# A change to a kernel

A Trainium2 kernel in raw Bass. Each change is traced through the code before it is run; then its result is given, and at the end why.

## The inputs

From the reference program:

~~~python
kernel_name = 'mk_macaron_d1_jaxref_r8_1ec511'
~~~

The reference program's inputs, by name, type and shape:

~~~text
L0_attn_x: float32 [2, 512, 512]
L0_attn_norm_w: float32 [512]
L0_attn_in_proj_w: float32 [18560, 512]
L0_attn_conv_w: float32 [10240, 4]
L0_attn_conv_b: float32 [10240]
L0_attn_dt_bias: float32 [128]
L0_attn_A_log: float32 [128]
L0_attn_Dp: float32 [128]
L0_attn_gnorm_w: float32 [8192]
L0_attn_out_proj_w: float32 [512, 8192]
L0_ffn_A: float32 [8, 16, 512]
L0_ffn_B: float32 [8, 512, 16]
L0_ffn_Wr: float32 [8, 512]
L0_ffn_br: float32 [8]
~~~

## The kernel

This version passes the check below. Parts that the changes do not touch are left out, as marked.

~~~python
from contextlib import ExitStack
import concourse.bass as bass
from concourse import mybir
F32 = mybir.dt.float32
F32R = mybir.dt.float32r
ALU = mybir.AluOpType
ACT = mybir.ActivationFunctionType
AX = mybir.AxisListType
LN_EPS = 1e-5
RMS_EPS = 1e-5
EXP_FLOOR = -128.0
def macaron(nc, x, norm_w, in_proj_w, conv_w, conv_b, dt_bias, A_log, Dp, gnorm_w, out_proj_w,
            ffn_A, ffn_B, ffn_Wr, ffn_br, out):
    P = 128
    NB, S, DM = x.shape
    T = NB * S
    NCH = S // P
# ... lines 18 to 20 left out
    DI = out_proj_w.shape[1]
    HP = DI // H
    CD, TAPS = conv_w.shape
    N = P
    G = (CD - DI) // (2 * N)
    TILES = DI // P
    TPG = TILES // G
    CT_ALL = CD // P
# ... lines 29 to 39 left out
    last_d = nc.dram_tensor("chunk_decay", [2 * NB, H], F32, kind="Internal").ap()
    with ExitStack() as ctx:
        sem = lambda name: ctx.enter_context(nc.semaphore(name))
        ps = lambda name, dt=F32: ctx.enter_context(nc.psum_tensor(name, [P, 2, 512], dt))
        size = nc.sbuf_usable_end - nc.sbuf_base - 160
        ctx.enter_context(nc.sbuf_tensor("arena", [P, size // 4], F32))
# ... lines 46 to 60 left out
        YG, yg_at = put("yg", [P, TPG, T], F32)
        YS, _ = put("yg_split", [P, 2, 2, 4, P], F32R)
        WOh, wo_at = put("wo_hi", [P, TPG, DM], F32R)
        WOl, _ = put("wo_lo", [P, TPG, DM], F32R)
# ... lines 65 to 70 left out
        sg, _ = put("silu_gate", [P, T], F32)
        HC, _ = put("hid_dt", [P, NT, P], F32)
        XD, xd_at = put("hid_dt_decay", [P, NB, NCH - 1, P], F32)
        ST, _ = put("states", [P, NB, NCH - 1, P], F32, at=xd_at)
        CSB, csb_at = put("cs_rows", [P, NT, P], F32)
        LM, lm_at = put("scores", [P, 2, NB, NCH, P], F32)
        WTbc = put("wt_bc", [P, 2, 2, KD, P], F32R, at=lm_at)[0]
        E, _ = put("decay_in", [P, NB, NCH, P], F32)
# ... lines 79 to 87 left out
        EL, _ = put("chunk_decays", [P, NB, 2, H], F32)
        SQ, _ = put("sum_sq", [P, T], F32)
        YQ, _ = put("yg_squared", [P, T], F32)
        ident, _ = put("ident", [P, P], F32)
        causal, _ = put("causal", [P, P], F32)
        cw, _ = put("conv_w", [P, CT_ALL, TAPS], F32)
        cb, _ = put("conv_b", [P, CT_ALL], F32)
        Dc, _ = put("D_col", [P, TILES], F32)
        gw, _ = put("gnorm_col", [P, TILES], F32)
# ... lines 97 to 101 left out
        rg, _ = put("rms_factor", [P, NT], F32)
# ... lines 103 to 113 left out
        MX = (Mixture("_first", yg_at, TPG * T * 4), Mixture("_second", ht_at, 2 * KD * T * 4))
# ... lines 115 to 134 left out
        cwr, _ = put("conv_w_rows", [CT_ALL, P * TAPS], F32, at=at); at += P * TAPS * 4
        cbr, _ = put("conv_b_rows", [CT_ALL, P], F32, at=at); at += P * 4
        gwr, _ = put("gnorm_rows", [TILES, P], F32, at=at); at += P * 4
        Drow, _ = put("D_rows", [P, H], F32, at=at); at += H * 4
        assert at <= wo_at + TPG * DM * 4
        at = wo_at + TPG * DM * 4
# ... lines 141 to 147 left out
        assert at <= wo_at + 2 * TPG * DM * 4
        psR, psP, psX, psD = ps("psR"), ps("psP"), ps("psX"), ps("psD")
        BANKS = {"R": psR, "P": psP, "X": psX, "D": psD}
        def family(tag):
            return ({b: [sem(f"{tag}_full_{b}{i}") for i in range(2)] for b in BANKS},
                    {b: [sem(f"{tag}_free_{b}{i}") for i in range(2)] for b in BANKS})
        o_full, o_free = family("once")
        t_full, t_free = o_full, o_free
        l_full, l_free = family("tail")
        PT = {"R": (1, 1), "P": (3, 3), "X": (3, 2), "D": (1, 1)}
        PL = {"R": (1, 2), "P": (2, 2), "X": (1, 1), "D": (5, 5)}
        Y0, XD0, YS0 = 4, 1, 1
        x_in = [sem(f"x_in{i}") for i in range(2)]; nw_in = sem("norm_w_in"); tab_in = sem("tables_in")
        ffw_in = sem("ffn_weights_in")
        rawh_in = sem("raw_hid_in"); rawg_in = sem("raw_gate_in"); rawo_in = sem("raw_out_in")
        rawb_in = sem("raw_b_in"); rawc_in = sem("raw_c_in")
        cs_in = sem("cs_rows_in"); last_in = sem("chunk_decay_in")
        scratch_out = sem("scratch_written"); y_out = sem("result_written")
        ident_ok = sem("identity_made"); const_ok = sem("constants_made"); pool_link = sem("pool_step")
        dve_link = sem("vector_step")
        ln_var = sem("ln_variance"); ln_fac = sem("ln_factor_made")
        xh_ok = sem("normed_made"); smx_in = sem("score_logits_made"); smx_exp = sem("score_exp_made")
        ls_ok = sem("low_scored_made"); xn_sq = sem("xn_squares_summed")
        h_ok = sem("h_made"); xr_ok = sem("residual_and_normed_added"); h_hi = sem("h_hi_made")
        wd_hi = sem("wt_dt_hi_made"); a_exp = sem("A_exp_made"); dt_act = sem("dt_scalar_step")
        cs_ok = sem("running_sums_made"); tok_ok = sem("dt_made")
        wth_hi = sem("wt_hid_hi_made"); wtg_hi = sem("wt_gate_hi_made"); wtb_hi = sem("wt_bc_hi_made")
        wo_hi = sem("wo_hi_made")
        tap_ok = sem("hid_tap_made"); conv_st = sem("hid_conv_step"); hid_ok = sem("hid_made")
        btap_ok = sem("bc_tap_made"); bconv_st = sem("bc_conv_step"); bc_ok = sem("bc_made")
        dif_ok = sem("exponents_made"); e_ok = sem("decay_in_made"); exp_ok = sem("decay_exp_made")
# ... lines 179 to 185 stand in the diff
            def group(g, last):
                tile(TPG * g, 0, g, first=True, end=False, last=False)
                with e.Fori(1, TPG - 1) as s:
                    tile(TPG * g + s, s, g, first=False, end=False, last=False)
                tile(TPG * g + TPG - 1, TPG - 1, g, first=False, end=not last, last=last)
                tail(g, last)
            with e.Fori(0, G - 1) as g:
                group(g, False)
            group(G - 1, True)
        def apart(e):
            e.nop(nofuse=True)
        ONCE = {}
        seen = {(b, i): 0 for b in BANKS for i in range(2)}
        def use(name, b, i):
            ONCE[name] = (b, i, seen[b, i])
            seen[b, i] += 1
        def ffn_weight_uses(f):
            use(f"A{f}", "R", 0); use(f"Wr{f}", "R", 1); use(f"B{f}", "P", 0)
        def ffn_uses(f):
            for k in range(NT):
                use(f"xT{f}{k}", "R", k % 2); use(f"low{f}{k}", "P", k % 2)
            for i in range(2):
                use(f"lsT{f}{i}", "X", i)
            for k in range(NT):
                use(f"ffn{f}{k}", "D", k % 2)
        use("WdT", "D", 1); use("bcW0", "X", 0); use("bcW1", "X", 1); use("tables", "D", 0)
# ... lines 212 to 216 left out
        for i in range(2):
            use(f"dt{i}", "P", i); use(f"bc0{i}", "D", i); use(f"bc1{i}", "X", i)
# ... lines 219 to 224 left out
        for i in range(2):
            use(f"CB{i}", "D", i); use(f"Bt{i}", "X", i)
        before_loop = dict(seen)
        BASE = {b: [seen[b, i] for i in range(2)] for b in BANKS}
        for b, i in seen:
            seen[b, i] += PT[b][i] * TILES - (2 if b == "P" else 0)
# ... lines 231 to 245 left out
        def bank(name):
            b, i, _ = ONCE[name]
            return BANKS[b][:, i, :]
# ... lines 249 to 255 left out
        def rows(e, dst, first, s):
            e.dma_start(dst[:].rearrange("p a d -> p (a d)"),
                         in_proj_w[bass.ds(first, P), :]).then_inc(s, 16)
        @block.sync
        def _(sp):
            def out_cols(t):
                sp.dma_start(raw_o[:], outw_d[:, :, bass.ds(t * P, P)]).then_inc(rawo_in, 16)
            def cs_rows(head):
                sp.dma_start(CSB[:].rearrange("p c i -> p (c i)"), cs_d[bass.ds(head, 1)].to_broadcast([P, T])
# ... lines 265 to 292 left out
            for b in range(NB):
                for c in range(2):
                    k = b * NCH + c + 1
                    sp.dma_start(last_d[2 * b + c].rearrange("(h a) -> h a", a=1),
                                 dtS[6][:, k:k + 1]).then_inc(scratch_out, 16)
            sp.wait_ge(scratch_out, 16 * (1 + 2 * NB))
            sp.wait_ge(h_ok, NT)
            cs_rows(0)
            sp.dma_start(EL[:].rearrange("p b c h -> p (b c h)"),
                         last_d.rearrange("(a k) h -> a (k h)", a=1).to_broadcast([P, 2 * NB * H])).then_inc(last_in, 16)
# ... lines 303 to 308 left out
            def tile(t, s, g, first, end, last):
                def next_head(h):
                    sp.wait_ge(dif_ok, 4 * t + 2 * h + 2)
                    apart(sp)
                    sp.wait_ge(e_ok, 2 * t + h + 1)
                    apart(sp)
# ... lines 315 to 318 left out
                sp.wait_ge(t_full["X"][0], BASE["X"][0] + 3 * t + 1)
                out_cols(t + 1)
                next_head(1)
                sp.wait_ge(t_full["P"][0], BASE["P"][0] + 3 * t + 3)
                rows(sp, raw_h, HID0 + (t + 3) * P, rawh_in)
                sp.wait_ge(t_full["P"][1], BASE["P"][1] + 3 * t + 3)
                rows(sp, raw_g, (t + 2) * P, rawg_in)
            def tail(g, last):
                if last:
                    sp.wait_ge(t_full["X"][1], BASE["X"][1] + PT["X"][1] * TILES)
                    load_mixture(sp, 1)
                    return
                sp.wait_ge(l_full["D"][1], 5 * g + 3)
                apart(sp)
                sp.wait_ge(l_full["X"][1], g + 1)
# ... lines 334 to 341 left out
        def _(pe):
            def transposes(name, blocks, out_ap=None):
                ready(pe, name)
                dst = bank(name) if out_ap is None else out_ap
# ... lines 346 to 358 left out
            def cb(psum, i):
                for c in range(NCH):
                    k = (i * NCH + c) * P
# ... lines 362 to 364 left out
            def b_tok(psum, i):
                for c in range(NCH):
                    k = (i * NCH + c) * P
# ... lines 368 to 377 left out
            def ffn(f):
                m = MX[f]
                for k in range(NT + 1):
# ... lines 381 to 383 left out
                    if k:
# ... lines 385 to 389 left out
                        for a in range(KD):
                            last = pe.matmul(bank(f"low{f}{j}")[:, 0:HR + FH], m.TT[:, j % 2, a], m.AT[:, a],
# ... lines 392 to 395 left out
                for k in range(NT):
# ... lines 397 to 403 left out
                    pe.matmul(bank(f"ffn{f}{k}"), LST[:, k], BTm[:], start=True, stop=True
                              ).then_inc(o_full["D"][k % 2], 1)
            def first_weights():
# ... lines 407 to 413 left out
                for rows in [cwr[:, k::TAPS] for k in range(TAPS)] + [cbr[:], gwr[:]]:
# ... lines 415 to 417 left out
                mm.then_inc(o_full["D"][0], 1)
# ... lines 419 to 428 left out
            def first(name, wt, b):
                ready(pe, name)
                i = ONCE[name]
                project(bank(name), wt, b).then_inc(o_full[i[0]][i[1]], 1)
            freed(pe, "WdT")
            freed(pe, "bcW0")
            for b in range(NB):
                for k in range(NCH * b, NCH * (b + 1)):
# ... lines 437 to 440 left out
            for b in range(NB):
                first(f"bc1{b}", WTf[1], b)
            freed(pe, "hW0")
            for b in range(NB):
# ... lines 445 to 452 left out
            for i in range(2):
                pe.wait_ge(bc_ok, 4)
                ready(pe, f"CB{i}")
                cb(bank(f"CB{i}"), i).then_inc(o_full["D"][i], 1)
                ready(pe, f"Bt{i}")
                b_tok(bank(f"Bt{i}"), i).then_inc(o_full["X"][i], 1)
# ... lines 459 to 461 left out
            def tile(t, s, g, first, end, last):
                def fill(b, i, k):
                    pe.wait_ge(t_free[b][i], BASE[b][i] + PT[b][i] * t + k)
                for b in range(NB):
                    pe.wait_ge(hid_ok, 2 * t + b + 1)
                    fill("R", b, 0)
                    for c in range(NCH):
                        k = (b * NCH + c) * P
# ... lines 470 to 481 left out
                fill("X", 0, 0)
                for a in range(KD):
                    mm = pe.transpose(psX[:, 0, a * P:(a + 1) * P], raw_o[:, a], ident[:])
                mm.then_inc(t_full["X"][0], 1)
# ... lines 486 to 489 left out
                for b in (1, 0):
                    pe.wait_ge(xd_ok, XD0 + 2 * t + b + 1)
                    fill("X", b, 1 - b)
                    for c in range(NCH - 1):
                        mm = pe.matmul(psX[:, b, c * P:(c + 1) * P], BTok[:, b * NCH + c], XD[:, b, c],
                                       start=True, stop=True)
                    mm.then_inc(t_full["X"][b], 1)
# ... lines 497 to 499 left out
                for b in range(NB):
                    fill("D", b, 0)
                    for h in range(2):
                        pe.wait_ge(m_ok[h], 2 * t + b + 1)
                    for c in range(NCH):
                        for h in range(2):
                            rows = slice(h * HP, (h + 1) * HP)
                            mm = pe.matmul(psD[rows, b, c * P:(c + 1) * P], HC[:, b * NCH + c, rows],
                                           LM[:, h, b, c], start=True, stop=True)
                    mm.then_inc(t_full["D"][b], 1)
# ... lines 510 to 523 left out
                for b in range(NB):
                    fill("X", b, 2 - b)
                    if b == 0:
                        fill("X", 1, 1)
                    for c in range(NCH - 1):
                        k = (b * NCH + c + 1) * P
                        mm = pe.matmul(psX[:, b, c * P:(c + 1) * P], ST[:, b, c], CT[:, k:k + P],
                                       start=True, stop=True)
                    mm.then_inc(t_full["X"][b], 1)
            def tail(g, last):
                def ended(b, i):
                    pe.wait_ge(t_free[b][i], BASE[b][i] + PT[b][i] * TPG * (g + 1) - (2 if last and b == "P" else 0))
                def d_use(m):
                    return m // 2 + (1 if m >= 4 and not last else 0)
                def share(m, hf):
                    if hf == 0:
                        if m < 2:
                            ended("D", m)
                        else:
                            pe.wait_ge(l_free["D"][m % 2], 5 * g + d_use(m))
                    pe.wait_ge(ys_ok, YS0 + 2 * NT * g + 2 * m + hf + 1)
                    n = 0
                    for j in range(4):
                        kt = 4 * hf + j
                        for y, w in ((YS[:, hf, 0, j], WOh), (YS[:, hf, 0, j], WOl), (YS[:, hf, 1, j], WOh)):
                            mm = pe.matmul(psD[:, m % 2], y, w[:, kt], start=(hf == 0 and n == 0),
                                           stop=(hf == 1 and n == 11))
                            n += 1
                    mm.then_inc(l_full["D"][m % 2] if hf else ys_used, 1)
                def b_or_c(q, b):
                    if q == 0:
                        if b == 0:
                            pe.wait_ge(l_free["R"][0], g + 1)
                        ended("P", b)
                    else:
                        if b == 0:
                            pe.wait_ge(l_free["R"][1], 2 * g + 1)
                        pe.wait_ge(l_free["P"][b], 2 * g + 1)
                    project(psP[:, b], WTbc[:, q], b).then_inc(l_full["P"][b], 1)
# ... lines 563 to 569 stand in the diff
                ended("X", 0)
                share(0, 0)
                if last:
                    share(0, 1)
                    squares()
                else:
                    for b in range(NB):
                        b_or_c(0, b)
                    share(0, 1)
                    b_or_c(1, 0)
                    squares()
                    b_or_c(1, 1)
                for m in range(1, NT):
                    if m == 4 and not last:
                        pe.wait_ge(bc_ok, 4 * (g + 2))
                        pe.wait_ge(l_free["D"][0], 5 * g + 2)
                        cb(psD[:, 0], 0).then_inc(l_full["D"][0], 1)
                        for i in range(2):
                            ended("X", i)
                            b_tok(psX[:, i], i).then_inc(l_full["X"][i], 1)
                        pe.wait_ge(l_free["D"][1], 5 * g + 2)
                        cb(psD[:, 1], 1).then_inc(l_full["D"][1], 1)
# ... lines 592 to 596 left out
                if not last:
                    for b, i in (("X", 0), ("X", 1), ("P", 0), ("P", 1), ("R", 0), ("R", 1)):
                        pe.wait_ge(l_free[b][i], PL[b][i] * (g + 1))
            every(pe, tile, tail)
            pe.wait_ge(l_free["D"][0], 5 * (G - 1) + 4)
            pe.wait_ge(l_free["D"][1], 5 * (G - 1) + 4)
            ffn(1)
        @block.scalar
        def _(act):
            def tap(dst, src, ct, looped=False):
                if looped:
                    apart(act)
                return act.activation(dst, src, ACT.Identity, scale=cw[:, bass.ds(ct, 1), TAPS - 1],
                                      bias=cb[:, bass.ds(ct, 1)])
# ... lines 611 to 614 left out
            def ffn_weights(f):
                m = MX[f]
                full(act, f"A{f}")
                act.activation(m.AT[:, :, 0:HR], bank(f"A{f}").rearrange("p (a c) -> p a c", a=KD), ACT.Copy
                               ).then_inc(free_sem(f"A{f}"), 1)
                full(act, f"Wr{f}")
                act.activation(m.AT[:, :, HR:], bank(f"Wr{f}")[:, 0:KD * FH].rearrange("p (a c) -> p a c", a=KD),
                               ACT.Copy).then_inc(free_sem(f"Wr{f}"), 1)
                full(act, f"B{f}")
                act.activation(BTm[:], bank(f"B{f}"), ACT.Copy).then_inc(free_sem(f"B{f}"), 1)
            def hi(name, wt, made):
                full(act, name)
                act.activation(flat(wt[:, 0]), bank(name), ACT.Copy).then_inc(made, 1)
            def ffn(f):
# ... lines 629 to 631 left out
                for k in range(NT):
# ... lines 633 to 635 left out
                    act.activation(flat(MX[f].TT[:, k % 2]), bank(f"xT{f}{k}"), ACT.Copy
# ... lines 637 to 644 left out
                for i in range(2):
                    full(act, f"lsT{f}{i}")
                    act.activation(flat(LST[:, 4 * i:4 * i + 4]), bank(f"lsT{f}{i}"),
# ... lines 648 to 659 left out
            for k in range(NT):
                full(act, f"hT{k}")
                act.activation(HTh[:, :, k * P:(k + 1) * P], bank(f"hT{k}").rearrange("p (a c) -> p a c", a=KD),
                               ACT.Copy).then_inc(h_hi, 1)
            act.wait_ge(tab_in, 16 * 6)
            freed(act, "tables")
# ... lines 666 to 672 left out
            def first_taps(q, b):
                full(act, f"bc{q}{b}")
                bc_taps(q, b, bank(f"bc{q}{b}"), TILES + G * q, False)
            first_taps(0, 0)
            for b in range(NB):
# ... lines 678 to 685 left out
            for b in range(NB):
# ... lines 687 to 693 left out
            for b in range(NB):
                full(act, f"h{b}")
                tap(hidT[:, b * S:(b + 1) * S], bank(f"h{b}"), 0).then_inc(tap_ok, 1)
            for name, dst in (("dttok", dtk), ("cstok", ctk), ("dctok", dck)):
                for i in range(2):
                    full(act, f"{name}{i}")
                    act.activation(dst[:, 4 * i:4 * i + 4], bank(f"{name}{i}").rearrange("p (c h) -> p c h", c=4),
                                   ACT.Copy).then_inc(free_sem(f"{name}{i}"), 1)
            for q in range(2):
                for b in range(NB):
                    freed(act, f"bc{q}{b}")
                    bc_silu(q, b)
            for b in range(NB):
# ... lines 707 to 710 left out
            act.wait_ge(scratch_out, 16 * (1 + 2 * NB))
            def share_hi(g, m, hf, last):
                if m and hf == 0:
                    act.wait_ge(ys_used, NT * g + m)
                if m and hf == 1:
                    k = (m - 1) // 2 + (1 if m - 1 >= 4 and not last else 0)
                    act.wait_ge(l_full["D"][(m - 1) % 2], 5 * g + k + 1)
                act.activation(YS[:, hf, 0], YG[:, 4 * hf:4 * hf + 4, m * P:(m + 1) * P], ACT.Copy
                               ).then_inc(ys_hi, 1)
            def tile(t, s, g, first, end, last):
                act.wait_ge(hid_ok, 2 * t + 2)
                act.wait_ge(ys_ok, YS0 + 2 * NT * g)
                apart(act)
                act.activation(YG[:, bass.ds(s, 1), :].rearrange("p a t -> p (a t)"), hidT[:], ACT.Copy,
                               scale=Dc[:, bass.ds(t, 1)]).then_inc(dh_ok, 1)
                def tap_next(b):
                    if not last:
                        act.wait_ge(dh_ok, t + 1)
                        act.wait_ge(t_full["R"][b], BASE["R"][b] + t + 1)
                        act.wait_ge(t_full["P"][b], BASE["P"][b] + 3 * t + 1)
                        tap(hidT[:, b * S:(b + 1) * S], psP[:, b], t + 1, True).then_inc(tap_ok, 1)
                def decay_exp(h, b):
                    act.wait_ge(dif_ok, 4 * t + 2 * h + b + 1)
# ... lines 734 to 740 stand in the diff
                gk = 0 if last else 1
                def gate(b):
                    act.wait_ge(t_full["P"][b], BASE["P"][b] + 3 * t + gk + 1)
                    act.activation(sg[:, b * S:(b + 1) * S], psP[:, b], ACT.Silu).then_inc(t_free["P"][b], 1)
                decay_exp(0, 0)
                tap_next(0)
                act.wait_ge(t_full["X"][0], BASE["X"][0] + 3 * t + 1)
                apart(act)
                act.activation(WOh[:, bass.ds(s, 1), :].rearrange("p a t -> p (a t)"), psX[:, 0], ACT.Copy,
                               scale=gw[:, bass.ds(t, 1)]).then_inc(wo_hi, 1)
                decay_in(0)
                tap_next(1)
                decay_exp(0, 1)
                decay_in(1)
                decay_exp(1, 0)
# ... lines 756 to 762 stand in the diff
                    for b in range(NB):
                        act.wait_ge(t_free["P"][b], BASE["P"][b] + 3 * t + 1)
                        act.activation(hidT[:, b * S:(b + 1) * S], hidT[:, b * S:(b + 1) * S], ACT.Silu
                                       ).then_inc(hid_ok, 1)
                if not last:
                    act.wait_ge(t_full["P"][0], BASE["P"][0] + 3 * t + 3)
                    act.activation(flat(WTh[:, 0]), psP[:, 0], ACT.Copy).then_inc(wth_hi, 1)
                    act.wait_ge(t_full["P"][1], BASE["P"][1] + 3 * t + 3)
                    act.activation(flat(WTg[:, 0]), psP[:, 1], ACT.Copy).then_inc(wtg_hi, 1)
            def tail(g, last):
                def taps(q, b):
                    act.wait_ge(l_full["P"][b], 2 * g + q + 1)
                    bc_taps(q, b, psP[:, b], TILES + G * q + g + 1, True)
                def silus(q):
                    for b in range(NB):
                        act.wait_ge(l_free["P"][b], 2 * g + q + 1)
                        bc_silu(q, b)
                if not last:
                    act.wait_ge(t_full["D"][1], BASE["D"][1] + TPG * (g + 1))
# ... lines 782 to 788 stand in the diff
                share_hi(g, 1, 0, last)
                if not last:
                    taps(0, 1)
                    act.wait_ge(t_full["X"][1], BASE["X"][1] + 2 * TPG * (g + 1))
                    taps(1, 0)
                share_hi(g, 1, 1, last)
                if not last:
                    taps(1, 1)
                if not last:
                    silus(0)
                    silus(1)
                for m in range(2, NT):
                    share_hi(g, m, 0, last)
                    share_hi(g, m, 1, last)
                    if m == 4 and last:
# ... lines 804 to 809 stand in the diff
            def link(ins):
                steps[0] += 1
                ins.then_inc(dve_link, 1)
                dve.wait_ge(dve_link, steps[0])
            def stats(k):
                return dve.bn_stats(bst[:, k], XR[:, k])
            def variance(i):
                h4 = slice(4 * i, 4 * i + 4)
                for k in range(4 * i, 4 * i + 4):
                    last = dve.bn_aggr(bag[:, k], bst[:, k])
                link(last)
                dve.tensor_scalar(rv[:, h4], bag[:, h4, 1], LN_EPS, None, ALU.add).then_inc(ln_var, 1)
            def normed(n, i):
                dve.wait_ge(ln_fac, (0, 2, 6)[n] + i + 1)
                for k in range(4 * i, 4 * i + 4):
                    dve.tensor_scalar(MX[n // 2].XH[:, k], XR[:, k], bag[:, k, 0:1], rs[:, k:k + 1], ALU.subtract,
                                      ALU.mult).then_inc(xh_ok, 1)
            def split_lo(dst, src, hi, done):
                dve.tensor_tensor(dst.rearrange("p a c -> p (a c)"), src,
                                  hi.rearrange("p a c -> p (a c)").bitcast(F32), ALU.subtract).then_inc(done, 1)
            def lo(name, wt, made, n):
                full(dve, name)
                dve.wait_ge(made, n)
                split_lo(wt[:, 1], bank(name), wt[:, 0], free_sem(name))
# ... lines 834 to 840 stand in the diff
                for h in range(2):
                    last = dve.tensor_copy(Dc[h * HP:(h + 1) * HP, :], Drow[h * HP:(h + 1) * HP, h::2])
                last.then_inc(free_sem("tables"), 1)
            def ffn(f):
                def low_out(k):
                    full(dve, f"low{f}{k}")
                    dve.tensor_copy(low[:, k], bank(f"low{f}{k}")[:, 0:HR + FH]).then_inc(free_sem(f"low{f}{k}"), 1)
                def logits(i):
                    h4 = slice(4 * i, 4 * i + 4)
                    for k in (4 * i + 2, 4 * i + 3):
                        freed(dve, f"low{f}{k}")
                    dve.wait_ge(ffw_in, 16 * (3 + KD) * (f + 1))
                    link(dve.tensor_tensor(lg[:, h4], low[:, h4, HR:], brb[:].unsqueeze(1).to_broadcast([P, 4, FH]),
                                           ALU.add))
                    link(dve.tensor_reduce(mx[:, h4], lg[:, h4], AX.X, ALU.max))
                    dve.tensor_tensor(lg[:, h4], lg[:, h4], mx[:, h4].unsqueeze(2).to_broadcast([P, 4, FH]),
                                      ALU.subtract).then_inc(smx_in, 1)
                def scored(i):
                    h4 = slice(4 * i, 4 * i + 4)
                    dve.wait_ge(smx_exp, 2 * f + i + 1)
                    link(dve.tensor_reduce(sm[:, h4], pe_[:, h4], AX.X, ALU.add))
                    link(dve.reciprocal(mx[:, h4], sm[:, h4]))
                    link(dve.scalar_tensor_tensor(out=pw[:, h4], in0=pe_[:, h4], scalar=FFN_SCALE,
                                                  in1=mx[:, h4].unsqueeze(2).to_broadcast([P, 4, FH]),
                                                  op0=ALU.mult, op1=ALU.mult))
                    for k in range(4 * i, 4 * i + 4):
                        last = dve.tensor_tensor(LS[:, k].rearrange("p (h r) -> p h r", h=FH),
                                                 low[:, k, 0:HR].rearrange("p (h r) -> p h r", h=FH),
                                                 pw[:, k].unsqueeze(2).to_broadcast([P, FH, FR]), ALU.mult)
# ... lines 870 to 884 left out
                for k in range(NT + 1):
                    if k < NT:
                        full(dve, f"ffn{f}{k}")
                        dve.tensor_tensor(XR[:, k], XR[:, k], bank(f"ffn{f}{k}"), ALU.add
# ... lines 889 to 899 left out
            def conv_tap(step, n, dst, src, ct, done, d):
                if d > 1:
                    dve.wait_ge(step, n + d - 1)
                dve.scalar_tensor_tensor(out=dst[:, d:S], in0=src[:, 0:S - d],
                                         scalar=cw[:, bass.ds(ct, 1), TAPS - 1 - d], in1=dst[:, d:S],
                                         op0=ALU.mult, op1=ALU.add
                                         ).then_inc(done if d == TAPS - 1 else step, 1)
            def conv(step, n, dst, src, ct, done):
                for d in range(1, TAPS):
# ... lines 909 to 919 left out
            def mean_sq(i):
                h4 = slice(4 * i, 4 * i + 4)
                dve.wait_ge(xn_sq, 4 * i + 4)
                dve.tensor_scalar(rv[:, h4], s2[:, h4], 1.0 / DM, RMS_EPS, ALU.mult, ALU.add).then_inc(ln_var, 1)
# ... lines 924 to 929 left out
            freed(dve, "tables")
            for k in range(NT + 2):
                if k < NT:
                    dve.wait_ge(ln_fac, 5 + k // 4)
                    dve.wait_ge(xh_ok, NT + 4 * (k // 4 + 1))
                    dve.scalar_tensor_tensor(out=HN[:, k], in0=MX[0].XH[:, k], scalar=rs[:, k:k + 1], in1=nwB[:],
                                             op0=ALU.mult, op1=ALU.mult).then_inc(h_ok, 1)
                if k >= 2:
# ... lines 938 to 940 left out
                    dve.tensor_tensor(HTl[:, :, j * P:(j + 1) * P], bank(f"hT{j}").rearrange("p (a c) -> p a c", a=KD),
                                      HTh[:, :, j * P:(j + 1) * P].bitcast(F32), ALU.subtract
                                      ).then_inc(free_sem(f"hT{j}"), 1)
            def dt_biased(b):
                full(dve, f"dt{b}")
                dve.tensor_scalar(dtS[0][:, b * S:(b + 1) * S], bank(f"dt{b}"), dtb[:], None, ALU.add
                                  ).then_inc(free_sem(f"dt{b}"), 1)
            def bc_conv_first(q, b):
                dve.wait_ge(btap_ok, 2 * q + b + 1)
                conv(bconv_st, 2 * (2 * q + b), (BT, CT)[q][:, b * S:(b + 1) * S], bank(f"bc{q}{b}"),
                     TILES + G * q, free_sem(f"bc{q}{b}"))
# ... lines 952 to 960 left out
            link(dve.tensor_scalar(negA[:], negA[:], -1.0, None, ALU.mult))
            for b in range(NB):
                freed(dve, f"dt{b}")
            dve.scalar_tensor_tensor(out=dtS[2][:], in0=dtS[0][:], scalar=0.0, in1=dtS[4][:], op0=ALU.max,
                                     op1=ALU.add).then_inc(tok_ok, 1)
            dve.wait_ge(tok_ok, 1)
            link(dve.tensor_scalar(dtS[1][:], dtS[2][:], negA[:], EXP_FLOOR, ALU.mult, ALU.max))
            dve.tensor_tensor_scan(dtS[4][:], dtS[6][:], dtS[1][:], 0.0, ALU.mult, ALU.add).then_inc(cs_ok, 1)
            for q, b in ((0, 1), (1, 0), (1, 1)):
                bc_conv_first(q, b)
            for b in range(NB):
                dve.wait_ge(tap_ok, b + 1)
                conv(conv_st, 2 * b, hidT[:, b * S:(b + 1) * S], bank(f"h{b}"), 0, free_sem(f"h{b}"))
            def mask_cb(psum, i, done):
                dve.tensor_tensor(GM[:, 4 * i:4 * i + 4], psum.rearrange("p (c i) -> p c i", c=NCH),
                                  causal[:].unsqueeze(1).to_broadcast([P, NCH, P]), ALU.mult).then_inc(done, 1)
            def copy_b(psum, i, done):
                dve.tensor_copy(BTok[:, 4 * i:4 * i + 4], psum.rearrange("p (c i) -> p c i", c=NCH)
                                ).then_inc(done, 1)
            dve.wait_ge(const_ok, 1)
            for i in range(2):
                full(dve, f"CB{i}")
                mask_cb(bank(f"CB{i}"), i, free_sem(f"CB{i}"))
                full(dve, f"Bt{i}")
                copy_b(bank(f"Bt{i}"), i, free_sem(f"Bt{i}"))
# ... lines 986 to 989 left out
            def share_lo(g, m, hf):
                dve.wait_ge(ys_hi, 2 * NT * g + 2 * m + hf + 1)
                dve.tensor_tensor(YS[:, hf, 1], YG[:, 4 * hf:4 * hf + 4, m * P:(m + 1) * P],
                                  YS[:, hf, 0].bitcast(F32), ALU.subtract).then_inc(ys_ok, 1)
            def tile(t, s, g, first, end, last):
                def exponents(h, b, chunks=range(NCH)):
                    if b == 0:
                        dve.wait_ge(cs_in, 16 * (2 * t + h + 1))
                    for c in chunks:
                        k = b * NCH + c
                        last_i = dve.tensor_scalar(LM[:, h, b, c], CSB[:, k], ctk[:, k, bass.ds(2 * t + h, 1)], 0.0,
                                                   ALU.subtract, ALU.min)
                    if c == NCH - 1:
                        last_i.then_inc(dif_ok, 1)
                def conv_next(b, d):
                    if not last:
                        if d == 1:
                            dve.wait_ge(tap_ok, 2 * t + b + 3)
                        conv_tap(conv_st, 4 * t + 4 + 2 * b, hidT[:, b * S:(b + 1) * S], psP[:, b], t + 1,
                                 t_free["P"][b], d)
                def score(b):
                    dve.wait_ge(exp_ok, 4 * t + b + 3)
                    dve.tensor_tensor(LM[:, 1, b], LM[:, 1, b], GM[:, b * NCH:(b + 1) * NCH], ALU.mult
                                      ).then_inc(m_ok[1], 1)
                for b in range(NB):
                    dve.wait_ge(t_full["D"][b], BASE["D"][b] + t)
# ... lines 1016 to 1018 left out
                for b in range(NB):
                    dve.wait_ge(t_full["R"][b], BASE["R"][b] + t + 1)
                    ch = slice(b * NCH, (b + 1) * NCH)
                    dve.tensor_tensor(by_head(HC[:, ch]), by_head(psR[:, b].rearrange("p (c i) -> p c i", c=NCH)),
                                      dtk[:, ch, bass.ds(2 * t, 2)].unsqueeze(3).to_broadcast([P, NCH, 2, HP]),
                                      ALU.mult).then_inc(t_free["R"][b], 1)
                exponents(0, 1, range(NCH - 1))
                conv_next(0, 1)
                dve.wait_ge(wo_hi, t + 1)
                dve.scalar_tensor_tensor(out=WOl[:, bass.ds(s, 1), :].rearrange("p a t -> p (a t)"), in0=psX[:, 0],
                                         scalar=gw[:, bass.ds(t, 1)],
                                         in1=WOh[:, bass.ds(s, 1), :].rearrange("p a t -> p (a t)").bitcast(F32),
                                         op0=ALU.mult, op1=ALU.subtract).then_inc(t_free["X"][0], 1)
                conv_next(0, 2)
                exponents(0, 1, [NCH - 1])
                conv_next(0, 3)
                halves = lambda a: a.rearrange("p b (h q) -> p b h q", h=2)
                def decayed(c):
                    dve.wait_ge(st_step, 4 * t + 2 * c - 1)
                    dve.tensor_tensor(halves(ST[:, :, c]), halves(ST[:, :, c - 1]),
                                      EL[:, :, c - 1, bass.ds(2 * t, 2)].unsqueeze(3).to_broadcast([P, NB, 2, HP]),
                                      ALU.mult).then_inc(st_step, 1)
                conv_next(1, 1)
                dve.wait_ge(t_full["X"][0], BASE["X"][0] + 3 * t + 2)
                dve.wait_ge(t_full["X"][1], BASE["X"][1] + 2 * t + 1)
# ... lines 1044 to 1051 left out
                dve.tensor_tensor(ST[:, :, 1], ST[:, :, 1], psX[:, :, P:2 * P], ALU.add).then_inc(st_step, 1)
# ... lines 1053 to 1055 left out
                for b in range(NB):
                    dve.tensor_tensor(ST[:, b, 2], ST[:, b, 2], psX[:, b, 2 * P:3 * P], ALU.add
                                      ).then_inc(t_free["X"][b], 1)
# ... lines 1059 to 1061 left out
                for b in range(NB):
                    dve.wait_ge(t_full["D"][b], BASE["D"][b] + t + 1)
                    y = YG[:, bass.ds(s, 1), b * S:(b + 1) * S].rearrange("p a t -> p (a t)")
                    dve.tensor_tensor(y, y, psD[:, b], ALU.add).then_inc(t_free["D"][b], 1)
                if not last:
                    for w, made, n, b in ((WTh, wth_hi, t + 3, 0), (WTg, wtg_hi, t + 2, 1)):
                        dve.wait_ge(made, n)
                        split_lo(w[:, 1], psP[:, b], w[:, 0], t_free["P"][b])
                for b in range(NB):
                    dve.wait_ge(t_full["X"][b], BASE["X"][b] + PT["X"][b] * t + 3 - b)
                    dve.wait_ge(e_ok, 2 * t + 2)
                    dve.tensor_tensor(E[:, b, 1:NCH], E[:, b, 1:NCH],
                                      psX[:, b, 0:(NCH - 1) * P].rearrange("p (c i) -> p c i", c=NCH - 1), ALU.mult
                                      ).then_inc(t_free["X"][b], 1)
            def tail(g, last):
                def bc_conv(q, b):
                    dve.wait_ge(btap_ok, 4 * (g + 1) + 2 * q + b + 1)
                    for d in range(1, TAPS):
                        conv_tap(bconv_st, 8 * (g + 1) + 2 * (2 * q + b), (BT, CT)[q][:, b * S:(b + 1) * S],
                                 psP[:, b], TILES + G * q + g + 1, l_free["P"][b], d)
                def mean_squares():
                    k = PL["R"][1] * g + (1 if last else 2)
                    dve.wait_ge(l_full["R"][1], k)
                    dve.tensor_scalar(vs[:], psR[:, 1, 0:NT], float(G) / DI, RMS_EPS, ALU.mult, ALU.add
                                      ).then_inc(l_free["R"][1], 1)
                def add(m):
                    k = m // 2 + (1 if m >= 4 and not last else 0)
                    dve.wait_ge(l_full["D"][m % 2], 5 * g + k + 1)
                    dve.scalar_tensor_tensor(out=XR[:, m], in0=psD[:, m % 2], scalar=rg[:, m:m + 1], in1=XR[:, m],
                                             op0=ALU.mult, op1=ALU.add).then_inc(l_free["D"][m % 2], 1)
                def added(m):
                    dve.wait_ge(l_free["D"][m % 2], 5 * g + m // 2 + 1)
                if not last:
# ... lines 1095 to 1100 stand in the diff
                share_lo(g, 1, 0)
                if not last:
                    bc_conv(0, 1)
                    bc_conv(1, 0)
                share_lo(g, 1, 1)
                mean_squares()
                if not last:
                    bc_conv(1, 1)
                dve.wait_ge(r_ok, g + 1)
                add(0)
                for m in range(2, NT):
                    share_lo(g, m, 0)
                    add(m - 1)
                    share_lo(g, m, 1)
                    if last:
                        added(m - 2)
                        stat = stats(m - 2)
                        if m == 5:
                            link(stat)
                            variance(0)
                        if m == 6:
                            normed(2, 0)
                    if m == 4 and not last:
                        dve.wait_ge(l_full["D"][0], 5 * g + 3)
                        mask_cb(psD[:, 0], 0, l_free["D"][0])
                        for i in range(2):
                            dve.wait_ge(l_full["X"][i], g + 1)
                            copy_b(psX[:, i], i, l_free["X"][i])
                        dve.wait_ge(l_full["D"][1], 5 * g + 3)
                        mask_cb(psD[:, 1], 1, l_free["D"][1])
                add(NT - 1)
# ... lines 1132 to 1141 left out
        def _(pool):
            steps = [0]
            def link(ins):
                steps[0] += 1
                ins.then_inc(pool_link, 1)
                pool.wait_ge(pool_link, steps[0])
            link(pool.memset(ident[:], 0.0))
            pool.affine_select(out=ident[:], in_=ident[:], compare_op=ALU.not_equal, fill=1.0, base=0,
                               pattern=[[-1, P]], channel_multiplier=1).then_inc(ident_ok, 1)
            link(pool.memset(half[:], -0.5))
            def inv_sqrt(dst, src, n, var, made):
                pool.wait_ge(var, n)
                pool.tensor_tensor(dst, src, half[:, 0:dst.shape[1]], ALU.pow).then_inc(made, 1)
            def ln_factor(n):
                h4 = slice(4 * (n % 2), 4 * (n % 2) + 4)
                inv_sqrt(rs[:, h4], rv[:, h4], n + 1, ln_var, ln_fac)
            ln_factor(0)
            ln_factor(1)
            pool.memset(ones[:], 1.0)
            link(pool.memset(causal[:], 1.0))
            link(pool.affine_select(out=causal[:], in_=causal[:], compare_op=ALU.is_ge, fill=0.0, base=0,
                                    pattern=[[1, P]], channel_multiplier=-1))
# ... lines 1164 to 1170 stand in the diff
                ln_factor(n)
# ... lines 1172 to 1202 stand in the diff
                    apart(pool)
                    ch = slice(b * NCH, b * NCH + NCH - 1)
                    by_head = lambda a: a.rearrange("p c (h q) -> p c h q", h=2)
                    pool.tensor_tensor(by_head(XD[:, b]), by_head(HC[:, ch]),
# ... lines 1207 to 1213 stand in the diff
                    pool.tensor_tensor(LM[:, 0, b], LM[:, 0, b], GM[:, b * NCH:(b + 1) * NCH], ALU.mult
                                       ).then_inc(m_ok[0], 1)
                if not first:
# ... lines 1217 to 1224 stand in the diff
                inv_sqrt(rg[:], vs[:], k, l_free["R"][1], r_ok)
                apart(pool)
                pool.memset(SQ[:], 0.0).then_inc(sq_zero, 1)
            every(pool, tile, tail)
            ln_factor(6)
            ln_factor(7)
_ORDER = ["x", "norm_w", "in_proj_w", "conv_w", "conv_b", "dt_bias", "A_log", "Dp", "gnorm_w", "out_proj_w",
          "A", "B", "Wr", "br"]
def kernel(L0_attn_x, L0_attn_norm_w, L0_attn_in_proj_w, L0_attn_conv_w, L0_attn_conv_b, L0_attn_dt_bias,
           L0_attn_A_log, L0_attn_Dp, L0_attn_gnorm_w, L0_attn_out_proj_w, L0_ffn_A, L0_ffn_B, L0_ffn_Wr,
           L0_ffn_br):
    import numpy as np
    import concourse.bacc as bacc
    from concourse.bass_utils import run_bass_kernel_spmd
    given = [L0_attn_x, L0_attn_norm_w, L0_attn_in_proj_w, L0_attn_conv_w, L0_attn_conv_b, L0_attn_dt_bias,
             L0_attn_A_log, L0_attn_Dp, L0_attn_gnorm_w, L0_attn_out_proj_w, L0_ffn_A, L0_ffn_B, L0_ffn_Wr,
             L0_ffn_br]
    nc = bacc.Bacc("TRN2", target_bir_lowering=False, num_devices=1)
    arrays, args = {}, []
    for name, a in zip(_ORDER, given):
        a = np.ascontiguousarray(a)
# ... lines 1246 to 1251 left out
~~~

## The check

Each version is built for the chip and then run in the instruction-level simulator with its race detector on. The run must end, and the outputs must be finite and agree with the reference within bounds. A version can fail by a data race, a semaphore race, a deadlock, NaN or inf, wrong values, a read of memory that it has not written, or a refusal by the build. The simulator fills memory that was never written with NaN and refuses most reads of bytes that still belong to an earlier tile. The race detector takes semaphore waits and drains, with what follows from them, as order. Queue order serves between TensorE's matmuls and transposes, except in the row-tile case below; on another engine it does not order a compute instruction's write after an earlier compute instruction's read, whatever the distance. It also counts as data races, when nothing orders them, two engines on one PSUM bank and 32-partition quadrant, reads included; two matmuls from different row tiles of one tiling mode into one bank and quadrant; and two Pool instructions in which different Q7 cores both read or both write the same 16 partitions, the cores being counted from each operand's start partition. A wait on an engine's compute instruction covers its earlier compute instructions. Most reads of SBUF or PSUM bytes last written under another tensor's name are refused, padding included.

## Change 1, to the kernel above

~~~diff
--- before.py
+++ after.py
@@ -179,7 +179,7 @@
         m_ok = [sem(f"scores_made_head{h}") for h in range(2)]
         xd_ok = sem("hid_dt_decay_made"); st_step = sem("state_step")
         dh_ok = sem("D_hid_made")
-        pool_y = sem("y_step"); r_ok = sem("rms_factor_made"); sq_zero = sem("sum_sq_cleared")
+        y_step = sem("y_step"); r_ok = sem("rms_factor_made"); sq_zero = sem("sum_sq_cleared")
         ys_hi = sem("ys_hi_made"); ys_ok = sem("ys_made"); ys_used = sem("ys_first_half_used")
         block = ctx.enter_context(nc.Block())
         def every(e, tile, tail):
@@ -563,7 +563,7 @@
                 def squares():
                     if last:
                         ended("R", 1)
-                    pe.wait_ge(pool_y, Y0 + 4 * TPG * (g + 1))
+                    pe.wait_ge(y_step, Y0 + 4 * TPG * (g + 1))
                     for k in range(NT):
                         mm = pe.matmul(psR[:, 1, k:k + 1], SQ[:, k * P:(k + 1) * P], ones[:], start=True, stop=True)
                     mm.then_inc(l_full["R"][1], 1)
@@ -734,7 +734,7 @@
                     act.activation(flat(LM[:, h, b]), flat(LM[:, h, b]), ACT.Exp).then_inc(exp_ok, 1)
                 def decay_in(h):
                     act.wait_ge(cs_in, 16 * (2 * t + h + 1))
-                    act.wait_ge(pool_y, Y0 + 4 * t - 3)
+                    act.wait_ge(y_step, Y0 + 4 * t - 3)
                     rows = slice(h * HP, (h + 1) * HP)
                     cs = CSB[rows].rearrange("p (b c) i -> p b c i", b=NB)
                     act.activation(E[rows, :, 1:NCH], cs[:, :, 1:NCH], ACT.Exp).then_inc(e_ok, 1)
@@ -756,7 +756,7 @@
                 decay_exp(1, 1)
                 if end or last:
                     share_hi(g, 0, 0, last)
-                act.wait_ge(pool_y, Y0 + 4 * t - 2)
+                act.wait_ge(y_step, Y0 + 4 * t - 2)
                 gate(0)
                 gate(1)
                 if not last:
@@ -782,7 +782,7 @@
                     for i in range(2):
                         act.wait_ge(l_full["R"][i], PL["R"][i] * g + 1)
                         act.activation(flat(WTbc[:, i, 0]), psR[:, i], ACT.Copy).then_inc(wtb_hi, 1)
-                act.wait_ge(pool_y, Y0 + 4 * TPG * (g + 1) - 2)
+                act.wait_ge(y_step, Y0 + 4 * TPG * (g + 1) - 2)
                 share_hi(g, 0, 1, last)
                 if not last:
                     taps(0, 0)
@@ -804,6 +804,20 @@
                         ffn_weights(1)
             every(act, tile, tail)
             ffn(1)
+        def state_part(e, t, s):
+            y4 = YG[:, bass.ds(s, 1), :].rearrange("p a (b c i) -> p (a b) c i", b=NB, c=NCH)
+            for b in range(NB):
+                e.wait_ge(t_free["X"][b], BASE["X"][b] + PT["X"][b] * (t + 1))
+                e.wait_ge(t_free["D"][b], BASE["D"][b] + t + 1)
+            apart(e)
+            e.tensor_tensor(y4[:, :, 1:NCH], y4[:, :, 1:NCH], E[:, :, 1:NCH], ALU.add).then_inc(y_step, 1)
+        def gated(e, t, s, last):
+            y = YG[:, bass.ds(s, 1), :].rearrange("p a t -> p (a t)")
+            for b in range(NB):
+                e.wait_ge(t_free["P"][b], BASE["P"][b] + 3 * t + (1 if last else 2))
+            e.wait_ge(y_step, Y0 + 4 * t + 1)
+            apart(e)
+            e.tensor_tensor(y, y, sg[:], ALU.mult).then_inc(y_step, 1)
         @block.vector
         def _(dve):
             steps = [0]
@@ -834,7 +848,8 @@
             def tables_out():
                 full(dve, "tables")
                 n = TAPS * CT_ALL
-                dve.tensor_copy(cw[:].rearrange("p t k -> p k t"), bank("tables")[:, 0:n].rearrange("p (k t) -> p k t", k=TAPS))
+                dve.tensor_copy(cw[:].rearrange("p t k -> p k t"),
+                                bank("tables")[:, 0:n].rearrange("p (k t) -> p k t", k=TAPS))
                 for dst in (cb, gw):
                     last = dve.tensor_copy(dst[:], bank("tables")[:, n:n + dst.shape[1]])
                     n += dst.shape[1]
@@ -1095,6 +1110,10 @@
                     for q in range(2):
                         dve.wait_ge(wtb_hi, 2 * g + q + 3)
                         split_lo(WTbc[:, q, 1], psR[:, q], WTbc[:, q, 0], l_free["R"][q])
+                else:
+                    dve.wait_ge(y_step, Y0 + 4 * (TILES - 1))
+                    state_part(dve, TILES - 1, TPG - 1)
+                    gated(dve, TILES - 1, TPG - 1, True)
                 share_lo(g, 0, 1)
                 if not last:
                     bc_conv(0, 0)
@@ -1164,7 +1183,7 @@
             pool.memset(SQ[:], 0.0).then_inc(sq_zero, 1)
             pool.wait_ge(sq_zero, 1)
             for k in range(Y0):
-                pool.memset(rg[:, k:k + 1], 1.0).then_inc(pool_y, 1)
+                pool.memset(rg[:, k:k + 1], 1.0).then_inc(y_step, 1)
             pool.memset(rg[:, Y0:Y0 + 1], 1.0).then_inc(xd_ok, 1)
             pool.memset(vs[:], 1.0).then_inc(const_ok, 1)
             for n in range(2, 6):
@@ -1172,31 +1191,17 @@
             pool.wait_ge(xh_ok, 2 * NT)
             for k in range(NT):
                 pool.tensor_tensor(XR[:, k], XR[:, k], MX[0].XH[:, k], ALU.add).then_inc(xr_ok, 1)
-            def state_part(t, s):
-                y4 = YG[:, bass.ds(s, 1), :].rearrange("p a (b c i) -> p (a b) c i", b=NB, c=NCH)
-                for b in range(NB):
-                    pool.wait_ge(t_free["X"][b], BASE["X"][b] + PT["X"][b] * (t + 1))
-                    pool.wait_ge(t_free["D"][b], BASE["D"][b] + t + 1)
-                apart(pool)
-                pool.tensor_tensor(y4[:, :, 1:NCH], y4[:, :, 1:NCH], E[:, :, 1:NCH], ALU.add).then_inc(pool_y, 1)
-            def gated(t, s, last):
-                y = YG[:, bass.ds(s, 1), :].rearrange("p a t -> p (a t)")
-                for b in range(NB):
-                    pool.wait_ge(t_free["P"][b], BASE["P"][b] + 3 * t + (1 if last else 2))
-                pool.wait_ge(pool_y, Y0 + 4 * t + 1)
-                apart(pool)
-                pool.tensor_tensor(y, y, sg[:], ALU.mult).then_inc(pool_y, 1)
             def squared(t, s, g):
                 y = YG[:, bass.ds(s, 1), :].rearrange("p a t -> p (a t)")
-                pool.wait_ge(pool_y, Y0 + 4 * t + 2)
+                pool.wait_ge(y_step, Y0 + 4 * t + 2)
                 apart(pool)
-                pool.tensor_tensor(YQ[:], y, y, ALU.mult).then_inc(pool_y, 1)
-                pool.wait_ge(pool_y, Y0 + 4 * t + 3)
+                pool.tensor_tensor(YQ[:], y, y, ALU.mult).then_inc(y_step, 1)
+                pool.wait_ge(y_step, Y0 + 4 * t + 3)
                 pool.wait_ge(sq_zero, g + 1)
-                pool.tensor_tensor(SQ[:], SQ[:], YQ[:], ALU.add).then_inc(pool_y, 1)
+                pool.tensor_tensor(SQ[:], SQ[:], YQ[:], ALU.add).then_inc(y_step, 1)
             def tile(t, s, g, first, end, last):
                 if not first:
-                    state_part(t - 1, s - 1)
+                    state_part(pool, t - 1, s - 1)
                 for b in range(NB):
                     pool.wait_ge(t_full["X"][b], BASE["X"][b] + PT["X"][b] * t)
                     pool.wait_ge(t_free["R"][b], BASE["R"][b] + t + 1)
@@ -1207,7 +1212,7 @@
                                        dck[:, ch, bass.ds(2 * t, 2)].unsqueeze(3).to_broadcast([P, NCH - 1, 2, HP]),
                                        ALU.mult).then_inc(xd_ok, 1)
                 if not first:
-                    gated(t - 1, s - 1, False)
+                    gated(pool, t - 1, s - 1, False)
                 for b in range(NB):
                     pool.wait_ge(exp_ok, 4 * t + b + 1)
                     apart(pool)
@@ -1217,8 +1222,9 @@
                     squared(t - 1, s - 1, g)
             def tail(g, last):
                 t = TPG * g + TPG - 1
-                state_part(t, TPG - 1)
-                gated(t, TPG - 1, last)
+                if not last:
+                    state_part(pool, t, TPG - 1)
+                    gated(pool, t, TPG - 1, False)
                 squared(t, TPG - 1, g)
                 k = PL["R"][1] * g + (1 if last else 2)
                 pool.wait_ge(l_full["R"][1], k)
~~~

### Trace

1. Hunks in order.
 - Semaphores: `pool_y` becomes `y_step`.
 - PE `squares`, ACT `decay_in`, the ACT wait before `gate` and the ACT tail wait are renamed, with thresholds unchanged.
 - New block-level `state_part(e, t, s)` and `gated(e, t, s, last)` touch YG, E and sg, wait on `t_free` X, D, P and `y_step`, and increment `y_step`.
 - `tables_out`: one line is split.
 - DVE tail gains an `else` for the last group: a wait on `y_step`, then both functions for tile TILES-1, slot TPG-1.
 - Pool: the Y0 memsets, `squared` and the calls in `tile` are renamed; the local definitions go; `tail` runs the two functions only when not last.

2. Names. `state_part` and `gated` use `apart`, `BASE`, `PT`, `t_free`, `YG`, `E`, `sg`, `NB`, `NCH`, all set earlier in the enclosing function. They stand before both engine blocks. Every printed `pool_y` is renamed. The left-out lines cannot be checked for the old name, and nothing printed points to one there.

3. Count of `y_step`. Pool's setup adds Y0 = 4. For each tile there are four increments: state part, gated, YQ square, SQ add. The values after tile t are 4+4t+1 to 4+4t+4.
 - First trip: `tile(0)` has `first=True`, so Pool adds nothing to `y_step`. In `tile(1)` Pool takes tile 0 from 4 to 8.
 - Middle group end: the tail does tile TPG·g+TPG-1 wholly on Pool, as before.
 - Last tile, T' = TILES-1: Pool's `tile(T')` finishes tile T'-1, leaving 4+4T'. DVE waits for exactly `Y0 + 4 * (TILES - 1)`. It then adds 1, waits `Y0 + 4 * t + 1`, and adds 1. Pool's `squared` waits `Y0 + 4 * t + 2`, adds, waits +3, adds. The end is 4+4·TILES, which is what PE's `Y0 + 4 * TPG * (g + 1)` asks at g = G-1.

4. Semaphore race? Can Pool and DVE increments both satisfy one wait? DVE's first increment follows a wait that needs every earlier Pool increment. Pool's next one follows a wait that needs both DVE increments. So the order is total: Pool, DVE, DVE, Pool, Pool. ACT's `Y0 + 4 * t - 2` for t = T' means gated of T'-1, which is Pool's; DVE's increments cannot arrive first. ACT's tail value, Y0+4·TILES-2, is DVE's gated. No ambiguous wait remains.

5. Does DVE order its own RAW? The Trainium skill's VectorE page says the drain does not make a same-engine read-after-write safe, so waits are needed.
 - YG: `dve.tensor_tensor(y, y, psD[:, b], ALU.add).then_inc(t_free["D"][b], 1)`; `state_part` waits `BASE["D"][b] + t + 1`, the count for this tile.
 - E: the multiply by psX increments `t_free["X"][b]`. X has 3 uses per tile for bank 0 and 2 for bank 1, and the wait is `PT["X"][b] * (t + 1)`, the last use of tile T', which is that multiply. E's earlier ACT write came before it, through `e_ok`.
 - gated rewrites y after `state_part`; `e.wait_ge(y_step, Y0 + 4 * t + 1)` covers it as both read and write.

6. sg. ACT's `gate(b)` for the last tile has gk = 0 and waits for fill 3t+1, then increments `t_free["P"][b]` to BASE+3t+1. DVE waits with `last=True`, giving BASE+3t+1. This agrees. The previous reader of sg, Pool's gated of T'-1, is before ACT's write through `Y0 + 4 * t - 2`.

7. Waits lost on Pool. The removed Pool waits were `t_free` X, D, P and `y_step` +1 for T'. What did they protect later on Pool?
 - `squared` reads y from DVE: the +2 wait covers both DVE instructions.
 - YQ is overwritten after the previous SQ add read it: that add gave value 4+4T', below +2, so it is covered.
 - SQ accumulation: the +3 wait also covers the previous SQ add.
 - `inv_sqrt(rg, ...)` waits `l_free["R"][1]` from DVE's `mean_squares`, which is after the earlier `add` calls that read rg.
 - `memset(SQ)` follows `l_full["R"][1]`, that is, PE's reads of SQ.
 Each later Pool access keeps its order.

8. Deadlock? DVE now stops in its tail before `share_lo(g, 0, 1)`. It needs Pool's `squared` of T'-1, which needs `exp_ok`, `t_free["R"]` and XD inputs for T', all produced in tile bodies. It needs `t_free["X"]` and `t_free["D"]`, both its own from the tile body. It needs `t_free["P"]` from ACT's `gate`, which needs Pool's gated of T'-1 and PE's fill inside the tile. ACT then waits for +2, which DVE supplies without waiting for ACT's tail. ACT does `share_hi(g, 0, 1)`, DVE's `share_lo` follows, and PE's `share(0, 1)` then runs. PE's `squares` waits for Pool's `squared`, which waits only on DVE's two increments. DVE's `mean_squares` comes later. No cycle appears. The first half-share, `share_hi(g, 0, 0, last)`, stands before `gate` and reads slots 0 to 3 only. The DVE line matching it is left out, within the tile.

9. Other races on YG. DVE writes slot 7. Pool's `squared` of T'-1 read slot 6 and is finished anyway. ACT's `share_hi` of half 1 reads slots 4 to 7 after +2. DVE's `share_lo` reads after `ys_hi`, which follows that ACT wait, so gated is covered. Later ACT half-shares follow in ACT order. YG slot 7 was first written by ACT for this tile (`dh_ok`) ahead of DVE's psD add; the exact DVE wait is in lines left out, and is not altered.

10. Operand legality. y4 with one slot is [P, NB, NCH-1, P], as is E's slice. sg and y are [P, T], fp32, in SBUF, starting at partition 0, so both inputs start in one quadrant and DVE's cross-quadrant hang does not apply. No PSUM operand is used. `group(G - 1, True)` runs once with Python integers for the final tile, so TILES-1 and TPG-1 match it. `apart` is a nop, already issued on other engines. `dve_link` counts are not touched. The `tables_out` split changes nothing.

11. Arithmetic. The add and multiply are the same operations on the same data. Only the engine differs, both in fp32, so values should agree.

12. Weighing. No fault was found. The riskiest new access is DVE's gated rewriting YG slot 7, read afterwards by Pool's `squared` and ACT's `share_hi`. `pool.wait_ge(y_step, Y0 + 4 * t + 2)` and ACT's `Y0 + 4 * TPG * (g + 1) - 2` close it. The shared semaphore is kept ordered by `dve.wait_ge(y_step, Y0 + 4 * (TILES - 1))`. The forecast is that the version should pass, the remaining doubt lying in the unseen lines.

Verdict before the run: it passes the check (chance of passing: 92 in 100).

### Result

The version passed the check.

## Why change 1 passed

A near version failed with a semaphore race:

~~~text
SemaphoreRace: DVE (I-5186) increments semaphore 183:y_step from 256 to 257 and is not ordered after Pool (I-5811)'s wait for it >= 255, which can be met by Pool (I-5809) (incremented it to 255) and also by this update: on hardware the wait may pass after either.
~~~

From that version to this one:

~~~diff
--- before.py
+++ after.py
@@ -849,5 +849,6 @@
                 full(dve, "tables")
                 n = TAPS * CT_ALL
-                dve.tensor_copy(cw[:].rearrange("p t k -> p k t"), bank("tables")[:, 0:n].rearrange("p (k t) -> p k t", k=TAPS))
+                dve.tensor_copy(cw[:].rearrange("p t k -> p k t"),
+                                bank("tables")[:, 0:n].rearrange("p (k t) -> p k t", k=TAPS))
                 for dst in (cb, gw):
                     last = dve.tensor_copy(dst[:], bank("tables")[:, n:n + dst.shape[1]])
@@ -1111,4 +1112,5 @@
                         split_lo(WTbc[:, q, 1], psR[:, q], WTbc[:, q, 0], l_free["R"][q])
                 else:
+                    dve.wait_ge(y_step, Y0 + 4 * (TILES - 1))
                     state_part(dve, TILES - 1, TPG - 1)
                     gated(dve, TILES - 1, TPG - 1, True)
~~~

The riskiest point is one semaphore, `y_step`, raised by two engines. The rule behind the message is that an increment which could also satisfy a wait that did not count it must be ordered after that wait or after the increments that the wait counted.

In the near version DVE went straight into `state_part(dve, TILES - 1, TPG - 1)`, whose printed waits are only on `t_free` X and D. Those do not show that Pool has passed `pool.wait_ge(y_step, Y0 + 4 * t + 3)` for the tile before. With Y0 = 4, the message's 256 before DVE's increment gives `4 + 4 * (TILES - 1)` = 256, so TILES = 64. For tile 62 that Pool wait is 4 + 248 + 3 = 255, the value in the message. Pool's YQ square raises the count to 255, and DVE's unordered increment could equally have met the wait.

The new `dve.wait_ge(y_step, Y0 + 4 * (TILES - 1))` asks for 256, which in that sequence only Pool's SQ add of tile 62 produces. That add stands behind the 255 wait in Pool's queue, so DVE's 257 follows it. Afterwards DVE gives 257 and 258, Pool's wait at 258 follows, and Pool gives 259 and 260, the value that PE's `squares` wants.

The trace in hindsight. The forecast was right. Step 4 decided it, with step 3's count: "DVE's first increment follows a wait that needs every earlier Pool increment", which is the wait the near version lacked.

Step 8 is false where it says that Pool's `squared` "waits only on DVE's two increments". It also waits for its own YQ square at `Y0 + 4 * t + 3` (259 for tile 63) and for `sq_zero`, `g + 1`. Both are raised by Pool itself, so the no-cycle finding stands.

Steps 2, 8 and 9 left points to unprinted lines: a leftover old name, DVE's first half-share and the DVE wait on `dh_ok`. The pass settles these for the checker. The chip was not run.

To carry over. When part of a chain counted on one semaphore moves to a second engine, check that the new engine's first increment is ordered, for every wait of the old engine that did not count this increment but could also be satisfied by it, after that wait or after the increments that the wait counted, not only after the data it reads.
